# Start values and hand-back signalling for the x1 output, routing-list and accumulate semaphores, with the zeroing of the spare output rows moved to another queue

A Trainium2 kernel in raw Bass, reviewed for correctness before it was run.

## The reference

~~~python
import numpy as np
import jax
import jax.numpy as jnp
def _softmax(x, axis=-1):
    return jax.nn.softmax(x, axis=axis)
def _gelu(x):
    return jax.nn.gelu(x, approximate=True)
def _silu(x):
    return jax.nn.silu(x)
def _sigmoid(x):
    return jax.nn.sigmoid(x)
def _layernorm(x, axis=-1, eps=1e-05):
    m = jnp.mean(x, axis=axis, keepdims=True)
    v = jnp.var(x, axis=axis, keepdims=True)
    return (x - m) / jnp.sqrt(v + eps)
def _scatter_add(tgt, idx, src, axis=0):
    return tgt.at[idx].add(src)
def _segment_sum(src, seg, n):
    return jax.ops.segment_sum(src, seg, n)
kernel_name = 'mk_adaln_d1_jaxref_r4_f38356'
def setup_inputs(seed: int=0):
    np.random.seed(seed)
    _w = jnp.asarray
    def _L0_attn_setup():
        import jax, jax.numpy as jnp
        import numpy as np
        HEADS = 16
        DIM_HEAD = 64
        SCALE = DIM_HEAD ** (-0.5)
        key = jax.random.key(seed)
        k1, k2, k3 = jax.random.split(key, 3)
        B, N, D = (4, 1024, 256)
        inner = HEADS * DIM_HEAD
        x = jax.random.normal(k1, (B, N, D), dtype=jnp.float32)
        w_qkv = jax.random.normal(k2, (D, 3 * inner), dtype=jnp.float32) * D ** (-0.5)
        w_out = jax.random.normal(k3, (inner, D), dtype=jnp.float32) * inner ** (-0.5)
        b_out = jnp.zeros((D,), dtype=jnp.float32)
        return {'x': x, 'w_qkv': w_qkv, 'w_out': w_out, 'b_out': b_out}
    _L0_attn_in = _L0_attn_setup()
    def _L0_ffn_setup():
        import jax, jax.numpy as jnp
        import numpy as np
        B, S, F, E, K = (4, 256, 256, 8, 2)
        H = 4 * F
        key = jax.random.key(seed)
        ks = jax.random.split(key, 7)
        def xavier(k, shape):
            fan_in, fan_out = (shape[-2], shape[-1])
            scale = jnp.sqrt(6.0 / (fan_in + fan_out))
            return jax.random.uniform(k, shape, jnp.float32, -scale, scale)
        return {'x': jax.random.normal(ks[0], (B, S, F), jnp.float32), 'Wg': xavier(ks[1], (F, E)), 'bg': jnp.zeros((E,), jnp.float32), 'W1': xavier(ks[2], (E, F, H)), 'b1': jnp.zeros((E, H), jnp.float32), 'W2': xavier(ks[3], (E, H, F)), 'b2': jnp.zeros((E, F), jnp.float32)}
    _L0_ffn_in = _L0_ffn_setup()
    _L0_c = _w((lambda *s: np.random.randn(*s).astype(np.float32) * 0.05)(1, 256))
    _L0_wmod = _w((lambda *s: np.random.randn(*s).astype(np.float32) * 0.05)(256, 6 * 256) * 256 ** (-0.5))
    _d = {'L0_attn_x': _L0_attn_in['x'], 'L0_attn_w_qkv': _L0_attn_in['w_qkv'], 'L0_attn_w_out': _L0_attn_in['w_out'], 'L0_attn_b_out': _L0_attn_in['b_out'], 'L0_ffn_Wg': _L0_ffn_in['Wg'], 'L0_ffn_bg': _L0_ffn_in['bg'], 'L0_ffn_W1': _L0_ffn_in['W1'], 'L0_ffn_b1': _L0_ffn_in['b1'], 'L0_ffn_W2': _L0_ffn_in['W2'], 'L0_ffn_b2': _L0_ffn_in['b2'], 'L0_c': _L0_c, 'L0_wmod': _L0_wmod}
    _x0 = _d['L0_attn_x']
    _d['L0_attn_x'] = jax.random.normal(jax.random.fold_in(jax.random.key(seed), 1), (1, 4096, 256), dtype=_x0.dtype)
    del _x0
    return _d
def reference(L0_attn_x, L0_attn_w_qkv, L0_attn_w_out, L0_attn_b_out, L0_ffn_Wg, L0_ffn_bg, L0_ffn_W1, L0_ffn_b1, L0_ffn_W2, L0_ffn_b2, L0_c, L0_wmod):
    def _L0_attn_ref(x, w_qkv, w_out, b_out):
        import jax, jax.numpy as jnp
        import numpy as np
        HEADS = 16
        DIM_HEAD = 64
        SCALE = DIM_HEAD ** (-0.5)
        B, N, D = x.shape
        inner = HEADS * DIM_HEAD
        qkv = x @ w_qkv
        q, k, v = jnp.split(qkv, 3, axis=-1)
        def to_heads(t):
            return t.reshape(B, N, HEADS, DIM_HEAD).transpose(0, 2, 1, 3)
        q, k, v = (to_heads(q), to_heads(k), to_heads(v))
        q = jax.nn.softmax(q * SCALE, axis=-1)
        k = jax.nn.softmax(k, axis=-2)
        context = jnp.einsum('bhnd,bhne->bhde', q, k)
        out = jnp.einsum('bhde,bhnd->bhne', context, v)
        out = out.transpose(0, 2, 1, 3).reshape(B, N, inner)
        return out @ w_out + b_out
    def _L0_ffn_ref(x, Wg, bg, W1, b1, W2, b2):
        import jax, jax.numpy as jnp
        import numpy as np
        B, S, F, E, K = (4, 256, 256, 8, 2)
        H = 4 * F
        gate_probs = jax.nn.softmax(x @ Wg + bg, axis=-1)
        k = K
        _, top_idx = jax.lax.top_k(gate_probs, k)
        expert_mask = jax.nn.one_hot(top_idx, gate_probs.shape[-1], dtype=gate_probs.dtype).sum(-2)
        selected = gate_probs * expert_mask
        selected = selected / (selected.sum(-1, keepdims=True) + 1e-08)
        h = jax.nn.gelu(jnp.einsum('bsf,efh->bseh', x, W1) + b1)
        expert_out = jnp.einsum('bseh,ehf->bsef', h, W2) + b2[None, None]
        return jnp.einsum('bsef,bse->bsf', expert_out, selected)
    x = L0_attn_x
    mod = (_silu(L0_c) @ L0_wmod).reshape(L0_c.shape[0], 6, 1, -1)
    sa, ca, ga, sb, cb, gb = (mod[:, 0], mod[:, 1], mod[:, 2], mod[:, 3], mod[:, 4], mod[:, 5])
    ga = (2 * (ga >= 0) - 1) * jnp.maximum(jnp.abs(ga), 0.25)
    gb = (2 * (gb >= 0) - 1) * jnp.maximum(jnp.abs(gb), 0.25)
    h = _layernorm(x, axis=-1) * (1 + ca) + sa
    x = x + ga * _L0_attn_ref(h, L0_attn_w_qkv, L0_attn_w_out, L0_attn_b_out)
    h = _layernorm(x, axis=-1) * (1 + cb) + sb
    x = x + gb * _L0_ffn_ref(h, L0_ffn_Wg, L0_ffn_bg, L0_ffn_W1, L0_ffn_b1, L0_ffn_W2, L0_ffn_b2)
    return x
_drawn_inputs = setup_inputs
def setup_inputs(seed=0):
    import zlib
    import numpy as np
    out = dict(_drawn_inputs(seed))
    spreads = {'L0_attn_b_out': (0.0, 0.32),
     'L0_ffn_bg': (0.0, 0.504),
     'L0_ffn_b1': (0.0, 0.512),
     'L0_ffn_b2': (0.0, 0.417)}
    factors = {}
    for name, (base, spread) in spreads.items():
        noise = np.random.default_rng([zlib.crc32(name.encode()), seed]).standard_normal(out[name].shape)
        drawn = base * np.exp(spread * noise) if base else spread * noise
        out[name] = jnp.asarray(drawn.astype(out[name].dtype))
    for name, factor in factors.items():
        out[name] = (out[name] * factor).astype(out[name].dtype)
    return out
~~~

## The kernel before

This version deadlocked:

~~~text
DeadlockException: Deadlock detected!
simulate(): machine quiescent with 8 timeline(s) still parked — deadlock:
  core 0 I-1214: parked on SemWait { wait: SyncWait { sync_type: semaphore, id: 120, ant_name: Some("s_var"), wait_mode: sem_ge_reg, wait_value: None, wait_reg: Some("Activation_tmp_1211") }, receive_overhead_ns: 8 }
  core 0 I-1216: parked on DeviceAcquire { device: Engine { engine: Activation, component: WAIT_STAGE }, role: OTHER, parts: DeviceParts { mask: 65535, mode: 0 } }
  core 0 I-1218: parked on DeviceAcquire { device: Engine { engine: Activation, component: WAIT_STAGE }, role: OTHER, parts: DeviceParts { mask: 65535, mode: 0 } }
  core 0 I-146: parked on SemWait { wait: SyncWait { sync_type: semaphore, id: 154, ant_name: Some("s_x1"), wait_mode: sem_ge_imm, wait_value: Some(6), wait_reg: None }, receive_overhead_ns: 0 }
  core 0 I-517: parked on SemWait { wait: SyncWait { sync_type: semaphore, id: 165, ant_name: Some("s_spot"), wait_mode: sem_ge_reg, wait_value: None, wait_reg: Some("Pool_tmp_514") }, receive_overhead_ns: 8 }
  core 0 I-5267: parked on SemWait { wait: SyncWait { sync_type: semaphore, id: 157, ant_name: Some("s_row"), wait_mode: sem_ge_reg, wait_value: None, wait_reg: Some("PE_tmp_5248") }, receive_overhead_ns: 12 }
  core 0 I-6337: parked on SemWait { wait: SyncWait { sync_type: semaphore, id: 155, ant_name: Some("s_x1out0"), wait_mode: sem_ge_reg, wait_value: None, wait_reg: Some("DVE_tmp_2654") }, receive_overhead_ns: 11 }
[cut]
~~~

Parts that the change does not touch are left out, as marked.

~~~python
from contextlib import ExitStack
import concourse.bass as bass
from concourse import mybir
F32 = mybir.dt.float32
F32R = mybir.dt.float32r
BF16 = mybir.dt.bfloat16
I32 = mybir.dt.int32
ALU = mybir.AluOpType
ACT = mybir.ActivationFunctionType
AX = mybir.AxisListType.X
P = 128
N = 4096
D = 256
C = D // P
HD = 1024
J = HD // P
DH = 64
TILES = N // P
ST = 4
SBN = TILES // ST
STOK = ST * P
E = 8
FH = 1024
M = FH // P
GT = 8
GROUPS = TILES // GT
BT = 256
BI = BT // P
CAP = N + BT
ROW = D + E + 1
MAXB = N // BT
EPS = 1e-5
SCALE = DH ** -0.5
BIG = 3.0e38
def bc(ap, axis, shape):
    return ap.unsqueeze(axis).to_broadcast(shape)
class Link:
# ... lines 38 to 43 left out
    def link_apart(self, ins, turn):
        self.link(ins)
        self.eng.sem_inc(turn, 1)
    def enter(self, reg):
        self.reg = reg
# ... lines 49 to 56 left out
def adaln_block(nc, x, w_qkv, w_out, b_out, Wg, bg, W1, b1, W2, b2, cvec, wmod, out):
    ctx = ExitStack()
    with ctx:
        def sb(name, shape, dt, stack=ctx):
            return stack.enter_context(nc.sbuf_tensor(name, shape, dt))
        def sem(name):
            return ctx.enter_context(nc.semaphore(name))
        ps = ctx.enter_context(nc.psum_tensor("ps", [P, 8, 512], F32))
# ... lines 65 to 88 left out
        blocks = sb("blocks", [P, E], I32)
        pad_id = sb("pad_id", [P, BI], I32)
        y_w = sb("y_w", [P, BI, E], F32)
        y_id = sb("y_id", [P, BI], I32)
        ctx_acc = sb("ctx_acc", [P, J, P], F32)
        k_sum = sb("k_sum", [P, J], F32)
# ... lines 95 to 138 left out
        b2_bc = sb("b2_bc", [P, E, D], F32, b_stack)
        listed = sb("listed", [P, BI, ROW], F32, b_stack)
        pad = sb("pad", [P, BI, ROW], F32, b_stack)
        bb_stack = ExitStack()
        ctx_n = sb("ctx_n", [P, J, P], F32, bb_stack)
# ... lines 144 to 173 left out
        w2_lo.append(sb("w2_lo1", [P, M, D], F32R, c_stack))
        xT_full = sb("xT_full", [P, C, BT], F32, c_stack)
        xT_hi = sb("xT_hi", [P, C, BT], F32R, c_stack)
        xT_lo = sb("xT_lo", [P, C, BT], F32R, c_stack)
        hid = sb("hid", [P, M, BT], F32, c_stack)
        hid_hi = sb("hid_hi", [P, M, BT], F32R, c_stack)
        hid_lo = sb("hid_lo", [P, M, BT], F32R, c_stack)
        y = sb("y", [P, BI, D], F32, c_stack)
        c_stack.close()
        b_stack.close()
        lists = nc.dram_tensor("lists", [E * CAP, ROW], F32).ap()
        h_store = nc.dram_tensor("h_store", [SBN, 2, P, C, STOK], F32).ap()
# ... lines 186 to 201 left out
        s_wlqk = sem("s_wlqk")
        s_wvT = sem("s_wvT")
        s_wvTc = sem("s_wvTc")
        s_x = sem("s_x")
        s_var = sem("s_var")
        s_rs = sem("s_rs")
        s_xn = sem("s_xn")
        s_xt = sem("s_xt")
        s_hhi = sem("s_hhi")
        s_hlo = sem("s_hlo")
        s_hk = sem("s_hk")
        s_hst = sem("s_hst")
        s_kt = sem("s_kt")
        s_nm = sem("s_nm")
        s_ke = sem("s_ke")
        s_al = sem("s_al")
        s_kT = sem("s_kT")
        s_khi = sem("s_khi")
        s_klo = sem("s_klo")
        s_ctx = sem("s_ctx")
        s_acc = sem("s_acc")
        s_q = sem("s_q")
        s_qs = sem("s_qs")
        s_qe = sem("s_qe")
        s_qr = sem("s_qr")
        s_qn = sem("s_qn")
        s_qhi = sem("s_qhi")
        s_qlo = sem("s_qlo")
        s_ctxn = sem("s_ctxn")
        s_cw = sem("s_cw")
        s_cwc = sem("s_cwc")
        s_fold = sem("s_fold")
        s_foldr = sem("s_foldr")
        s_xb = [sem(f"s_xb{i}") for i in range(2)]
        s_hb = [sem(f"s_hb{i}") for i in range(2)]
        s_at = sem("s_at")
        s_x1 = sem("s_x1")
        s_x1out = [sem(f"s_x1out{i}") for i in range(2)]
        s_row = sem("s_row")
        s_rT = sem("s_rT")
        s_rTc = sem("s_rTc")
        s_lg = sem("s_lg")
        s_lgs = sem("s_lgs")
        s_pe = sem("s_pe")
        s_ch = sem("s_ch")
        s_rk = sem("s_rk")
        s_spot = sem("s_spot")
        s_list = [sem(f"s_list{i}") for i in range(2)]
        s_counts = sem("s_counts")
        s_pad = sem("s_pad")
        s_padw = sem("s_padw")
        s_zero = sem("s_zero")
        s_b2 = sem("s_b2")
        s_wraw = sem("s_wraw")
        s_whi = sem("s_whi")
        s_wlo = sem("s_wlo")
        s_rows = sem("s_rows")
        s_meta = sem("s_meta")
        s_bt = sem("s_bt")
        s_bhi = sem("s_bhi")
        s_blo = sem("s_blo")
        s_f1 = sem("s_f1")
        s_gelu = sem("s_gelu")
        s_hid = sem("s_hid")
        s_f2 = sem("s_f2")
        s_y = sem("s_y")
        s_added = sem("s_added")
        s_done = sem("s_done")
        s_turn = sem("s_turn")
        s_turn_dve = sem("s_turn_dve")
        s_turn_pe = sem("s_turn_pe")
        s_turn_pool = sem("s_turn_pool")
        s_dve = sem("s_dve")
        s_pool = sem("s_pool")
        TWO = 2
        FOUR = 4
        ONE = 1
        DMA2 = 32
        LISTED = 16 * 2 * GT
        G_END = 2 * LISTED
        CREDIT = 16
        KT, TR, CX = 4, 6, 7
        AT, RT, LG, RK = 0, 2, 4, 6
        XTB, Y0 = 4, 5
        x_t = x.rearrange("a (t p) d -> p (a t) d", p=P)
        out_t = out[0:N, :].rearrange("(t p) d -> p t d", p=P)
        def three(pairs):
            ops = [(a, b) for (ah, al), (bh, bl) in pairs for a, b in ((ah, bh), (ah, bl), (al, bh))]
            return [(a, b, i == 0, i == len(ops) - 1) for i, (a, b) in enumerate(ops)]
        def superblocks(eng, body):
            with eng.Fori(0, SBN - 2) as s:
                body(s, True, True)
            body(SBN - 2, True, False)
            body(SBN - 1, False, False)
        def experts(eng, reg, body):
            def one(e, par, last):
                nb = eng.value_load(blocks[0:1, bass.ds(e, 1)], min_val=1, max_val=MAXB)
                body(e, par, nb, last)
            with eng.Fori(0, E // 2 - 1) as ep:
                one(ep * 2, 0, False)
                one(ep * 2 + 1, 1, False)
            one(E - 2, 0, False)
            one(E - 1, 1, True)
        def block_counter(eng, name):
            reg = eng.alloc_register(name)
            eng.reg_mov(reg, 0)
            return reg
        def now(eng, reg):
            return eng.snap(reg, min_val=0, max_val=N // BT * 2 + E)
        block = ctx.enter_context(nc.Block())
        @block.sync
        def _(sp):
            def wait_reg(s, value):
                sp.wait_ge(s, value)
                sp.sem_inc(s_turn, 1)
            sp.dma_start(c_rows[:, :], cvec.rearrange("a (c p) -> (a c) p", p=P)).then_inc(s_c, 16)
            sp.dma_start(b1_rows[:, :], b1.rearrange("e (m p) -> (e m) p", p=P)).then_inc(s_c, 16)
            sp.dma_start(x_in[:, :, :], x_t[:, 0:ST, :]).then_inc(s_x, 16)
            sp.dma_start(wmod_sb[:, :, :], wmod.rearrange("(c p) n -> p c n", p=P)).then_inc(s_wmod, 16)
            sp.dma_start(wqk_raw[:, :, :], w_qkv[:, 0:2 * HD].rearrange("(c p) n -> p c n", p=P)).then_inc(s_wqk, 16)
            sp.dma_start(bo_bc[:, :], b_out.partition_broadcast(P)).then_inc(s_small, 16)
            sp.dma_start(bg_bc[:, :], bg.partition_broadcast(P)).then_inc(s_small, 16)
            sp.dma_start(wg_raw[:, :, :], Wg.rearrange("(c p) e -> p c e", p=P)).then_inc(s_small, 16)
            sp.dma_start(wv_raw[:, :, :], w_qkv[:, 2 * HD:3 * HD].rearrange("(c p) n -> p c n", p=P)).then_inc(s_fold_in, 16)
            sp.dma_start(wout_sb[:, :, :], w_out.rearrange("(j p) n -> p j n", p=P)).then_inc(s_fold_in, 16)
            def spread(s, load_next, reuse):
                if load_next:
                    wait_reg(s_xn, s + 1)
                    sp.dma_start(x_in[:, :, :], x_t[:, bass.ds((s + 1) * ST, ST), :]).then_inc(s_x, 16)
                if reuse:
                    wait_reg(s_kt, (s - 1) * J)
                wait_reg(s_hlo, (s + 1) * C)
                if s is 0 or s is 1:
                    par = s
                else:
                    par = s & 1
                sp.dma_start(h_k[:, bass.ds(par, 1), :, :, :].rearrange("p a b c t -> p (a b c t)").bitcast(F32),
                             h_q[:, :, :, :].rearrange("p b c t -> p (b c t)").bitcast(F32)).then_inc(s_hk, 16)
                sp.dma_start(h_store[bass.ds(s, 1), :, :, :, :].rearrange("a b p c t -> p (a b) (c t)"),
                             h_q[:, :, :, :].rearrange("p b c t -> p b (c t)").bitcast(F32)).then_inc(s_hst, 16)
            spread(0, True, False)
            spread(1, True, False)
            with sp.Fori(2, SBN - 1) as s:
                spread(s, True, True)
            spread(SBN - 1, False, True)
            sp.wait_ge(s_ctx, SBN * J + TWO)
            sp.wait_ge(s_acc, SBN * J + TWO)
            sp.wait_ge(s_qlo, TILES)
            sp.wait_ge(s_al, SBN * J)
            sp.wait_ge(s_hk, 16 * SBN)
            sp.wait_ge(s_hst, 16 * SBN)
            def load_group(g):
                par = g % 2
                if g >= 2:
                    sp.wait_ge(s_row, (g - 1) * GT)
                    sp.wait_ge(s_at, (g - 1) * GT)
                for part in range(2):
                    for u in range(2):
                        sp.dma_start(h_b[:, par, part, u, :, :].rearrange("p c t -> p (c t)").bitcast(F32),
                                     h_store[2 * g + u, part, :, :, :].rearrange("p c t -> p (c t)")).then_inc(s_hb[par], 16)
                sp.dma_start(x_b[:, par, :, :], x_t[:, g * GT:(g + 1) * GT, :]).then_inc(s_xb[par], 16)
            load_group(0)
            sp.dma_start(w1_raw[:, :, :], W1[0, :, :].rearrange("(c p) n -> p c n", p=P)).then_inc(s_wraw, 16)
            sp.dma_start(w2_raw[:, :, :], W2[0, :, :].rearrange("(m p) n -> p m n", p=P)).then_inc(s_wraw, 16)
            sp.dma_start(b2_bc[:, :, :].rearrange("p e d -> p (e d)"), b2.rearrange("e d -> (e d)").partition_broadcast(P)).then_inc(s_b2, 16)
            load_group(1)
            sp.wait_ge(s_pad, 2)
            sp.dma_start(out[N:N + BT, :].rearrange("(p i) d -> p i d", i=BI), pad[:, :, 0:D]).then_inc(s_zero, 16)
            for g in range(GROUPS):
                if 1 <= g < GROUPS - 1:
                    load_group(g + 1)
                for half in range(2):
                    sp.wait_ge(s_x1, g * GT + half * 4 + 4 + TWO)
                    t0 = g * GT + half * 4
                    sp.dma_start(out_t[:, t0:t0 + 4, :], x1[:, half * 4:half * 4 + 4, :]).then_inc(s_x1out[half], 16)
            sp.wait_ge(s_counts, 1)
            with sp.Fori(0, E) as e:
                n = sp.value_load(counts[0:1, bass.ds(e, 1)], min_val=0, max_val=N)
                sp.dma_start(lists[bass.ds(e * CAP + n, BT), :].rearrange("(p i) c -> p i c", i=BI), pad[:, :, :]).then_inc(s_padw, 16)
            sp.wait_ge(s_padw, 16 * E)
            for par in range(2):
                sp.wait_ge(s_list[par], G_END + CREDIT)
            g = block_counter(sp, "g_sp")
            def load_rows(e, b):
                gv = now(sp, g)
                wait_reg(s_meta, gv + ONE)
                wait_reg(s_bt, gv + ONE)
                sp.dma_start(listed[:, :, :], lists[bass.ds(e * CAP + b * BT, BT), :].rearrange("(p i) c -> p i c", i=BI)).then_inc(s_rows, 16)
                sp.reg_add(g, g, 1)
            def expert(e, par, nb, last):
                if not last:
                    wait_reg(s_wlo, e + 1)
                    sp.dma_start(w1_raw[:, :, :], W1[bass.ds(e + 1, 1), :, :].rearrange("a (c p) n -> p (a c) n", p=P)).then_inc(s_wraw, 16)
                    sp.dma_start(w2_raw[:, :, :], W2[bass.ds(e + 1, 1), :, :].rearrange("a (m p) n -> p (a m) n", p=P)).then_inc(s_wraw, 16)
                with sp.Fori(0, nb) as b:
                    load_rows(e, b)
            experts(sp, g, expert)
            load_rows(0, 0)
            sp.wait_ge(s_done, 1)
            for half in range(2):
                sp.wait_ge(s_x1out[half], 16 * GROUPS + CREDIT)
            sp.wait_ge(s_zero, 16)
        @block.gpsimd
        def _(pool):
            for s in s_list:
                pool.sem_inc(s, CREDIT)
            pool.sem_inc(s_added, DMA2)
            pool.memset(ident[:, :], 0.0).then_inc(s_pool, 1)
            pool.memset(before_bf[:, :], 1.0).then_inc(s_pool, 1)
            pool.wait_ge(s_pool, 2)
            pool.affine_select(out=ident[:, :], in_=ident[:, :], compare_op=ALU.not_equal, fill=1.0,
                               base=0, pattern=[[-1, P]], channel_multiplier=1).then_inc(s_const, 1)
            pool.affine_select(out=before_bf[:, :], in_=before_bf[:, :], compare_op=ALU.is_gt, fill=0.0,
                               base=0, pattern=[[1, P]], channel_multiplier=-1).then_inc(s_const, 1)
            pool.memset(ones_bf[:, :], 1.0).then_inc(s_const, 1)
            pool.iota(lane[:, :], pattern=[[-1, E]], base=E, channel_multiplier=0,
                      allow_small_or_imprecise_dtypes=True).then_inc(s_const, 1)
            pool.iota(list_start[:, :], pattern=[[CAP, E]], base=0, channel_multiplier=0,
                      allow_small_or_imprecise_dtypes=True).then_inc(s_const, 1)
            pool.iota(list_next[:, :], pattern=[[CAP, E]], base=0, channel_multiplier=0,
                      allow_small_or_imprecise_dtypes=True).then_inc(s_const, 1)
            pool.iota(token_of[:, :], pattern=[[P, GT]], base=0, channel_multiplier=1,
                      allow_small_or_imprecise_dtypes=True).then_inc(s_const, 1)
            pool.iota(pad_id[:, :], pattern=[[1, BI]], base=N, channel_multiplier=BI).then_inc(s_const, 1)
            pool.wait_ge(s_whqk, 1)
            pool.tensor_tensor(wqk_lo[:, :, 0:HD], wqk_raw[:, :, 0:HD], wqk_hi[:, :, 0:HD].bitcast(F32), ALU.subtract).then_inc(s_wlqk, 1)
            with pool.Fori(0, SBN) as s:
                for i in range(ST):
                    pool.wait_ge(s_qr, s * ST + (i + 1))
                    qe = q_exp[:, i % 2, :].rearrange("p (h d) -> p h d", d=DH)
                    pool.tensor_tensor(qe, qe, bc(q_rec[:, i % 2, :], 2, [P, 2 * J, DH]), ALU.mult).then_inc(s_qn, 1)
                    pool.wait_ge(s_qhi, s * ST + (i + 1))
                    qh = q_hl[:, bass.ds(s & 1, 1), i, :, :, :].rearrange("p a j l d -> p (a j) l d")
                    pool.tensor_tensor(qh[:, :, 1, :], q_exp[:, i % 2, :].rearrange("p (j d) -> p j d", d=P),
                                       qh[:, :, 0, :].bitcast(F32), ALU.subtract).then_inc(s_qlo, 1)
            with pool.Fori(0, GROUPS // 2) as gg:
                for par in range(2):
                    pool.wait_ge(s_spot, gg * 2 + (par + 1 + TWO))
                    pool.sem_inc(s_turn_pool, 1)
                    for i in range(GT):
                        for k in range(2):
                            pool.indirect_dma_start(lists[:, :], bass.IndirectOffsetOnAxis(ap=spot_i[:, par, i, k:k + 1], axis=0),
                                                    rows[:, par, i, :], None).then_inc(s_list[par], 16)
            for half in range(2):
                pool.wait_ge(s_x1out[half], 16 * GROUPS + CREDIT)
            pool.wait_ge(s_zero, 16)
            pool.wait_ge(s_counts, 1)
            g = block_counter(pool, "g_pool")
            def expert(e, par, nb, last):
                if not last:
                    pool.wait_ge(s_whi, e * 2 + 3)
                    pool.tensor_tensor(w1_lo[1 - par][:, :, :], w1_raw[:, :, :], w1_hi[1 - par][:, :, :].bitcast(F32), ALU.subtract).then_inc(s_pool, 1)
                    pool.wait_ge(s_whi, e * 2 + 4)
                    pool.tensor_tensor(w2_lo[1 - par][:, :, :], w2_raw[:, :, :], w2_hi[1 - par][:, :, :].bitcast(F32), ALU.subtract).then_inc(s_wlo, 1)
                with pool.Fori(0, nb) as b:
                    gv = now(pool, g)
                    for i in range(BI):
                        pool.wait_ge(s_y, gv * 2 + (i + 1 + TWO))
                        pool.wait_ge(s_added, gv * 32 + (16 * i + DMA2))
                        pool.sem_inc(s_turn_pool, 1)
                        pool.indirect_dma_start(out[:, :], bass.IndirectOffsetOnAxis(ap=y_id[:, i:i + 1], axis=0),
                                                y[:, i, :], None, compute_op=ALU.add).then_inc(s_added, 16)
                    pool.reg_add(g, g, 1)
            experts(pool, g, expert)
            pool.wait_ge(s_added, now(pool, g) * 32 + DMA2)
            pool.sem_inc(s_done, 1)
        @block.scalar
        def _(act):
            act.sem_inc(s_ke, TWO)
            act.sem_inc(s_rTc, TWO)
            act.sem_inc(s_gelu, FOUR)
            def inverse_root(y, v, count):
                act.wait_ge(s_var, count)
                act.activation(y, v, ACT.Ln).then_inc(s_ln, 1)
                act.wait_ge(s_ln, count)
                act.activation(y, y, ACT.Exp, scale=-0.5).then_inc(s_rs, 1)
            def h_hi(s, c, buffers_used):
                act.wait_ge(s_xt, s * C + (c + 1))
                if buffers_used and c == 0:
                    act.wait_ge(s_q, s * ST)
                    act.wait_ge(s_hk, s * 16)
                    act.wait_ge(s_hst, s * 16)
                act.activation(h_q[:, 0, c, :], ps[:, c, :], ACT.Identity, bias=modc[:, 0, c:c + 1],
                               scale=modc[:, 1, c:c + 1]).then_inc(s_hhi, 1)
            def q_e(s, i):
                act.wait_ge(s_qs, s * ST + (i + 1))
                act.activation(q_exp[:, i % 2, :], q_exp[:, i % 2, :], ACT.Exp, scale=SCALE).then_inc(s_qe, 1)
            def q_hi(s, i):
                act.wait_ge(s_qn, s * ST + (i + 1))
                qh = q_hl[:, bass.ds(s & 1, 1), i, :, :, :].rearrange("p a j l d -> p (a j) l d")
                act.activation(qh[:, :, 0, :], q_exp[:, i % 2, :].rearrange("p (j d) -> p j d", d=P), ACT.Copy).then_inc(s_qhi, 1)
            inverse_root(ln_y[:, :], ln_v[:, :], 1)
            act.wait_ge(s_cTc, 1)
            act.activation(silu_t[:, :], silu_c[:, :], ACT.Exp, scale=-1.0).then_inc(s_silu_e, 1)
            act.wait_ge(s_modr, 1)
            for c in range(C):
# ... lines 498 to 557 left out
            def block_hi(n):
                act.wait_ge(s_bt, n + 1 + ONE)
                for c in range(C):
                    last = act.activation(xT_hi[:, c, :], ps[:, XTB, c * BT:(c + 1) * BT], ACT.Identity,
                                          bias=modc[:, 2, c:c + 1], scale=modc[:, 3, c:c + 1])
                last.then_inc(s_bhi, 1)
            block_hi(0)
            def expert(e, par, nb, last):
                with act.Fori(0, nb) as b:
                    gv = now(act, g)
                    for k in range(M // 2):
                        act.wait_ge(s_f1, gv * 4 + (k + 1))
                        act.wait_ge(s_hid, gv * 4 + (k + 1))
                        for m in (2 * k, 2 * k + 1):
                            ins = act.activation(hid[:, m, :], ps[:, k, (m % 2) * BT:(m % 2 + 1) * BT], ACT.Gelu_apprx_tanh,
                                                 bias=b1_col[:, bass.ds(e, 1), m])
                        ins.then_inc(s_gelu, 1)
# ... lines 575 to 578 left out
        def _(dve):
            chain = Link(dve, s_dve)
            link = chain.link
            for s in (s_klo, s_acc, s_x1, s_lgs, s_spot, s_y):
                dve.sem_inc(s, TWO)
            dve.sem_inc(s_hid, FOUR)
            dve.sem_inc(s_meta, ONE)
            def newton(r, y, v, t):
                link(dve.tensor_tensor(t, y, y, ALU.mult))
# ... lines 588 to 590 left out
            def variance(s):
# ... lines 592 to 595 left out
                if not (isinstance(s, int) and s == 0):
                    dve.wait_ge(s_xn, s)
                    dve.sem_inc(s_turn_dve, 1)
                for t in range(ST):
                    last = dve.bn_aggr(ln_a[:, t, :], ln_s[:, t, :])
# ... lines 601 to 744 left out
            dve.memset(chosen_bf[:, GT:GT + 1, :], 0.0)
            link(dve.memset(pad[:, :, :], 0.0))
            dve.wait_ge(s_const, 8)
            dve.tensor_copy(pad[:, :, ROW - 1].bitcast(I32), pad_id[:, :]).then_inc(s_pad, 1)
            dve.sem_inc(s_pad, 1)
            dve.wait_ge(s_fold, 1)
            link(dve.tensor_tensor(fold[:, :, :], ps[:, 4:6, 0:D], bc(gates[:, 0, :], 1, [P, C, D]), ALU.mult))
            link(dve.tensor_copy(fold_hi[:, :, :], fold[:, :, :]))
            dve.tensor_tensor(fold_lo[:, :, :], fold[:, :, :], fold_hi[:, :, :].bitcast(F32), ALU.subtract).then_inc(s_foldr, 1)
            def tile(gg, par, i):
                t = gg * 2 * GT + (par * GT + i)
                dve.wait_ge(s_at, t + 1)
                link(dve.tensor_tensor(x1[:, i, :], ps[:, AT + i % 2, 0:D], x_b[:, par, i, :], ALU.add))
                dve.sem_inc(s_x1, 1)
                chain.link_apart(dve.bn_stats(bn_s[:, :], x1[:, i, :]), s_turn_dve)
                link(dve.bn_aggr(bn_a[:, i, :], bn_s[:, :]))
                dve.tensor_scalar(bn_v[:, i:i + 1], bn_a[:, i, 1:2], EPS, None, ALU.add).then_inc(s_var, 1)
            def tile_rows(gg, par, i):
                dve.wait_ge(s_rs, gg * 2 * GT + (par * GT + i + 1 + SBN))
                one = slice(i, i + 1)
                newton(bn_r[:, one], bn_y[:, one], bn_v[:, one], bn_t[:, one])
                dve.tensor_scalar(rows[:, par, i, 0:D], x1[:, i, :], bn_a[:, i, 0:1], bn_r[:, one], ALU.subtract, ALU.mult).then_inc(s_row, 1)
            def route(gg, par):
                shape = [P, GT, E]
                g = gg * 2 + par
                dve.wait_ge(s_lg, (g + 1) * GT + TWO)
                link(dve.tensor_tensor(probs[:, :, :], ps[:, LG + par, 0:GT * E].rearrange("p (t e) -> p t e", e=E),
                                       bc(bg_bc[:, :], 1, shape), ALU.add))
                link(dve.tensor_reduce(red[:, :], probs[:, :, :], AX, ALU.max))
                dve.tensor_tensor(probs[:, :, :], probs[:, :, :], bc(red[:, :], 2, shape), ALU.subtract).then_inc(s_lgs, 1)
                dve.wait_ge(s_pe, g + 1)
                link(dve.tensor_reduce(red[:, :], probs[:, :, :], AX, ALU.add))
                link(dve.reciprocal(red[:, :], red[:, :]))
                link(dve.tensor_tensor(probs[:, :, :], probs[:, :, :], bc(red[:, :], 2, shape), ALU.mult))
                for k, p in ((0, probs), (1, rest)):
                    link(dve.tensor_reduce(red[:, :], p[:, :, :], AX, ALU.max))
                    link(dve.tensor_tensor(cand[:, :, :], p[:, :, :], bc(red[:, :], 2, shape), ALU.is_equal))
                    link(dve.tensor_tensor(cand[:, :, :], cand[:, :, :], bc(lane[:, :], 1, shape), ALU.mult))
                    link(dve.tensor_reduce(red[:, :], cand[:, :, :], AX, ALU.max))
                    link(dve.tensor_tensor(pick[:, k, :, :], cand[:, :, :], bc(red[:, :], 2, shape), ALU.is_equal))
                    if k == 0:
                        link(dve.scalar_tensor_tensor(rest[:, :, :], pick[:, 0, :, :], -4.0, probs[:, :, :], ALU.mult, ALU.add))
                link(dve.tensor_tensor(chosen[:, :, :], pick[:, 0, :, :], pick[:, 1, :, :], ALU.add))
                dve.tensor_copy(chosen_bf[:, 0:GT, :], chosen[:, :, :]).then_inc(s_ch, 1)
                dve.wait_ge(s_ch, g + 1)
                link(dve.tensor_tensor(chosen[:, :, :], probs[:, :, :], chosen[:, :, :], ALU.mult))
                link(dve.tensor_reduce(red[:, :], chosen[:, :, :], AX, ALU.add))
                link(dve.tensor_scalar(red[:, :], red[:, :], 1e-8, None, ALU.add))
                link(dve.reciprocal(red[:, :], red[:, :]))
                dve.tensor_tensor(rows[:, par, :, D:D + E], chosen[:, :, :], bc(red[:, :], 2, shape), ALU.mult)
                link(dve.tensor_copy(rows[:, par, :, ROW - 1].bitcast(I32), token_of[:, :]))
                link(dve.tensor_scalar(token_of[:, :], token_of[:, :], float(GT * P), None, ALU.add))
                dve.wait_ge(s_rk, g + 1)
                link(dve.tensor_tensor(spot[:, :, :], ps[:, RK + par, 0:GT * E].rearrange("p (t e) -> p t e", e=E),
                                       bc(list_next[:, :], 1, shape), ALU.add))
                link(dve.tensor_tensor(list_next[:, :], list_next[:, :], ps[:, RK + par, GT * E:(GT + 1) * E], ALU.add))
                for k in range(2):
                    link(dve.tensor_tensor(cand[:, :, :], spot[:, :, :], pick[:, k, :, :], ALU.mult))
                    link(dve.tensor_reduce(spot_k[:, k, :], cand[:, :, :], AX, ALU.add))
                dve.tensor_copy(spot_i[:, par, :, :].rearrange("p t k -> p k t"), spot_k[:, :, :]).then_inc(s_spot, 1)
            chain.end()
            with dve.Fori(0, GROUPS // 2) as gg:
                for par in range(2):
                    chain.begin()
                    dve.wait_ge(s_xb[par], gg * 16 + 16)
                    dve.wait_ge(s_list[par], gg * LISTED + CREDIT)
                    link(dve.tensor_tensor(x_b[:, par, :, :], x_b[:, par, :, :], bc(bo_bc[:, :], 1, [P, GT, D]), ALU.add))
                    for i in range(GT):
                        if i % 4 == 0:
                            dve.wait_ge(s_x1out[i // 4], gg * 32 + (16 * par + CREDIT))
                        tile(gg, par, i)
                        if i:
                            tile_rows(gg, par, i - 1)
                    tile_rows(gg, par, GT - 1)
                    route(gg, par)
                    chain.end()
            chain.begin()
            dve.wait_ge(s_b2, 16)
            dve.tensor_tensor(b2_bc[:, :, :], b2_bc[:, :, :], bc(gates[:, 1, :], 1, [P, E, D]), ALU.mult)
            def w_hi(par):
                dve.tensor_copy(w1_hi[par][:, :, :], w1_raw[:, :, :]).then_inc(s_whi, 1)
                link(dve.tensor_tensor(w2_raw[:, :, :], w2_raw[:, :, :], bc(gates[:, 1, :], 1, [P, M, D]), ALU.mult))
                dve.tensor_copy(w2_hi[par][:, :, :], w2_raw[:, :, :]).then_inc(s_whi, 1)
            link(dve.tensor_tensor(counts_f[:, :], list_next[:, :], list_start[:, :], ALU.subtract))
            link(dve.tensor_copy(counts[:, :], counts_f[:, :]))
            link(dve.tensor_scalar(counts_f[:, :], counts_f[:, :], float(BT - 1), None, ALU.add))
            link(dve.tensor_copy(blocks[:, :], counts_f[:, :]))
            link(dve.tensor_scalar(blocks[:, :], blocks[:, :], BT.bit_length() - 1, None, ALU.arith_shift_right))
            link(dve.tensor_scalar(blocks[:, :], blocks[:, :], 1, None, ALU.max))
            dve.sem_inc(s_counts, 1)
            dve.wait_ge(s_wraw, 32)
            w_hi(0)
            dve.wait_ge(s_whi, 2)
            dve.tensor_tensor(w1_lo[0][:, :, :], w1_raw[:, :, :], w1_hi[0][:, :, :].bitcast(F32), ALU.subtract)
            dve.tensor_tensor(w2_lo[0][:, :, :], w2_raw[:, :, :], w2_hi[0][:, :, :].bitcast(F32), ALU.subtract).then_inc(s_wlo, 1)
            g = block_counter(dve, "g_dve")
            for par in range(2):
                dve.wait_ge(s_list[par], G_END + CREDIT)
                dve.wait_ge(s_x1out[par], 16 * GROUPS + CREDIT)
            def block_lo(n):
                dve.wait_ge(s_bhi, n + 1)
                if not isinstance(n, int):
                    dve.wait_ge(s_blo, n)
                for c in range(C):
                    last = dve.tensor_scalar(xT_full[:, c, :], ps[:, XTB, c * BT:(c + 1) * BT], modc[:, 3, c:c + 1],
                                             modc[:, 2, c:c + 1], ALU.mult, ALU.add)
                link(last)
                dve.tensor_tensor(xT_lo[:, :, :], xT_full[:, :, :], xT_hi[:, :, :].bitcast(F32), ALU.subtract).then_inc(s_blo, 1)
            block_lo(0)
            chain.end()
            def expert(e, par, nb, last_expert):
                if not last_expert:
                    chain.begin()
                    dve.wait_ge(s_wraw, e * 32 + 64)
                    dve.wait_ge(s_f2, now(dve, g) * 2 + TWO)
                    w_hi(1 - par)
                    chain.end()
                with dve.Fori(0, nb) as b:
                    chain.begin()
                    gv = now(dve, g)
                    for k in range(M // 2):
                        dve.wait_ge(s_gelu, gv * 4 + (k + 1 + FOUR))
                        if k == 0:
                            dve.wait_ge(s_f2, gv * 2 + TWO)
                        m = slice(2 * k, 2 * k + 2)
                        link(dve.tensor_copy(hid_hi[:, m, :], hid[:, m, :]))
                        dve.tensor_tensor(hid_lo[:, m, :], hid[:, m, :], hid_hi[:, m, :].bitcast(F32), ALU.subtract).then_inc(s_hid, 1)
                        if k == 0:
                            dve.wait_ge(s_rows, gv * 16 + 16)
                            dve.wait_ge(s_added, gv * 32 + DMA2)
                            dve.tensor_copy(y_w[:, :, :], listed[:, :, D:D + E])
                            dve.tensor_copy(y_id[:, :], listed[:, :, ROW - 1].bitcast(I32)).then_inc(s_meta, 1)
                    def rows_out(i):
                        dve.wait_ge(s_f2, gv * 2 + (i + 1 + TWO))
                        dve.wait_ge(s_added, gv * 32 + (16 * i + 16))
                        link(dve.tensor_tensor(y[:, i, :], ps[:, Y0 + i, 0:D], b2_bc[:, bass.ds(e, 1), :].rearrange("p a d -> p (a d)"), ALU.add))
                        dve.tensor_scalar(y[:, i, :], y[:, i, :], y_w[:, i, bass.ds(e, 1)], None, ALU.mult).then_inc(s_y, 1)
                    rows_out(0)
                    block_lo(gv + 1)
                    rows_out(1)
                    chain.end()
                    dve.reg_add(g, g, 1)
            experts(dve, g, expert)
        @block.tensor
        def _(pe):
            for s in (s_kT, s_ctx, s_lg, s_f2):
                pe.sem_inc(s, TWO)
            pe.sem_inc(s_bt, ONE)
            pe.wait_ge(s_const, 1)
            pe.wait_ge(s_c, 32)
# ... lines 895 to 1042 left out
            def block_T(n):
                pe.wait_ge(s_rows, n * 16 + 16)
                for c in range(C):
                    for i in range(BI):
                        last = pe.transpose(ps[:, XTB, c * BT + i * P:c * BT + (i + 1) * P], listed[:, i, c * P:(c + 1) * P], ident[:, :])
                last.then_inc(s_bt, 1)
            block_T(0)
            def expert(e, par, nb, last_expert):
                pe.wait_ge(s_wlo, e + 1)
                pe.sem_inc(s_turn_pe, 1)
                with pe.Fori(0, nb) as b:
                    gv = now(pe, g)
                    pe.wait_ge(s_blo, gv + 1)
                    for m in range(M):
# ... lines 1057 to 1060 left out
                        for w, a, st, sp_ in three([((w1_hi[par][:, c, col], w1_lo[par][:, c, col]), (xT_hi[:, c, :], xT_lo[:, c, :])) for c in range(C)]):
                            last = pe.matmul(ps[:, k, (m % 2) * BT:(m % 2 + 1) * BT], w, a, start=st, stop=sp_)
                        if m % 2:
                            last.then_inc(s_f1, 1)
# ... lines 1065 to 1078 left out
_INS = ['L0_attn_x', 'L0_attn_w_qkv', 'L0_attn_w_out', 'L0_attn_b_out', 'L0_ffn_Wg', 'L0_ffn_bg', 'L0_ffn_W1',
        'L0_ffn_b1', 'L0_ffn_W2', 'L0_ffn_b2', 'L0_c', 'L0_wmod']
def kernel(**inputs):
# ... lines 1082 to 1087 left out
    for name in _INS:
        a = _np.ascontiguousarray(inputs[name])
        arrays[f"in_{name}"] = a
        args.append(nc.dram_tensor(f"in_{name}", a.shape, _mybir.dt.from_np(a.dtype), kind="ExternalInput").ap())
    args.append(nc.dram_tensor("out", (N + BT, D), _mybir.dt.float32, kind="ExternalOutput").ap())
# ... lines 1093 to 1096 left out
~~~

## The change

The change gives `s_x1out` the starting credit that its waits already assume, so that the vector engine can write `x1` for the first group. It takes hand-made credits off the semaphores that Pool's DMAs raise. A separate `s_free` pair tells the vector engine when `rows` and `spot_i` may be reused. The spare output rows are now zeroed by two Pool DMAs whose completions supply the base count of 32 on `s_added`, which makes `s_zero` unnecessary.

~~~diff
--- before.py
+++ after.py
@@ -246,12 +246,12 @@
         s_ch = sem("s_ch")
         s_rk = sem("s_rk")
         s_spot = sem("s_spot")
         s_list = [sem(f"s_list{i}") for i in range(2)]
+        s_free = [sem(f"s_free{i}") for i in range(2)]
         s_counts = sem("s_counts")
         s_pad = sem("s_pad")
         s_padw = sem("s_padw")
-        s_zero = sem("s_zero")
         s_b2 = sem("s_b2")
         s_wraw = sem("s_wraw")
         s_whi = sem("s_whi")
         s_wlo = sem("s_wlo")
@@ -313,8 +313,10 @@
         def _(sp):
             def wait_reg(s, value):
                 sp.wait_ge(s, value)
                 sp.sem_inc(s_turn, 1)
+            for s in s_x1out:
+                sp.sem_inc(s, CREDIT)
             sp.dma_start(c_rows[:, :], cvec.rearrange("a (c p) -> (a c) p", p=P)).then_inc(s_c, 16)
             sp.dma_start(b1_rows[:, :], b1.rearrange("e (m p) -> (e m) p", p=P)).then_inc(s_c, 16)
             sp.dma_start(x_in[:, :, :], x_t[:, 0:ST, :]).then_inc(s_x, 16)
             sp.dma_start(wmod_sb[:, :, :], wmod.rearrange("(c p) n -> p c n", p=P)).then_inc(s_wmod, 16)
@@ -365,9 +367,8 @@
             sp.dma_start(w2_raw[:, :, :], W2[0, :, :].rearrange("(m p) n -> p m n", p=P)).then_inc(s_wraw, 16)
             sp.dma_start(b2_bc[:, :, :].rearrange("p e d -> p (e d)"), b2.rearrange("e d -> (e d)").partition_broadcast(P)).then_inc(s_b2, 16)
             load_group(1)
             sp.wait_ge(s_pad, 2)
-            sp.dma_start(out[N:N + BT, :].rearrange("(p i) d -> p i d", i=BI), pad[:, :, 0:D]).then_inc(s_zero, 16)
             for g in range(GROUPS):
                 if 1 <= g < GROUPS - 1:
                     load_group(g + 1)
                 for half in range(2):
@@ -379,9 +380,9 @@
                 n = sp.value_load(counts[0:1, bass.ds(e, 1)], min_val=0, max_val=N)
                 sp.dma_start(lists[bass.ds(e * CAP + n, BT), :].rearrange("(p i) c -> p i c", i=BI), pad[:, :, :]).then_inc(s_padw, 16)
             sp.wait_ge(s_padw, 16 * E)
             for par in range(2):
-                sp.wait_ge(s_list[par], G_END + CREDIT)
+                sp.wait_ge(s_list[par], G_END)
             g = block_counter(sp, "g_sp")
             def load_rows(e, b):
                 gv = now(sp, g)
                 wait_reg(s_meta, gv + ONE)
@@ -399,14 +400,12 @@
             load_rows(0, 0)
             sp.wait_ge(s_done, 1)
             for half in range(2):
                 sp.wait_ge(s_x1out[half], 16 * GROUPS + CREDIT)
-            sp.wait_ge(s_zero, 16)
         @block.gpsimd
         def _(pool):
-            for s in s_list:
-                pool.sem_inc(s, CREDIT)
-            pool.sem_inc(s_added, DMA2)
+            for s in s_free:
+                pool.sem_inc(s, 1)
             pool.memset(ident[:, :], 0.0).then_inc(s_pool, 1)
             pool.memset(before_bf[:, :], 1.0).then_inc(s_pool, 1)
             pool.wait_ge(s_pool, 2)
             pool.affine_select(out=ident[:, :], in_=ident[:, :], compare_op=ALU.not_equal, fill=1.0,
@@ -441,12 +440,17 @@
                     for i in range(GT):
                         for k in range(2):
                             pool.indirect_dma_start(lists[:, :], bass.IndirectOffsetOnAxis(ap=spot_i[:, par, i, k:k + 1], axis=0),
                                                     rows[:, par, i, :], None).then_inc(s_list[par], 16)
+                    if par == 1:
+                        for q in range(2):
+                            pool.wait_ge(s_list[q], gg * LISTED + LISTED)
+                            pool.sem_inc(s_free[q], 1)
             for half in range(2):
                 pool.wait_ge(s_x1out[half], 16 * GROUPS + CREDIT)
-            pool.wait_ge(s_zero, 16)
             pool.wait_ge(s_counts, 1)
+            for i in range(BI):
+                pool.dma_start(out[N + i * P:N + (i + 1) * P, :], pad[:, i, 0:D]).then_inc(s_added, 16)
             g = block_counter(pool, "g_pool")
             def expert(e, par, nb, last):
                 if not last:
                     pool.wait_ge(s_whi, e * 2 + 3)
@@ -806,9 +810,9 @@
             with dve.Fori(0, GROUPS // 2) as gg:
                 for par in range(2):
                     chain.begin()
                     dve.wait_ge(s_xb[par], gg * 16 + 16)
-                    dve.wait_ge(s_list[par], gg * LISTED + CREDIT)
+                    dve.wait_ge(s_free[par], gg + 1)
                     link(dve.tensor_tensor(x_b[:, par, :, :], x_b[:, par, :, :], bc(bo_bc[:, :], 1, [P, GT, D]), ALU.add))
                     for i in range(GT):
                         if i % 4 == 0:
                             dve.wait_ge(s_x1out[i // 4], gg * 32 + (16 * par + CREDIT))
@@ -838,9 +842,9 @@
             dve.tensor_tensor(w1_lo[0][:, :, :], w1_raw[:, :, :], w1_hi[0][:, :, :].bitcast(F32), ALU.subtract)
             dve.tensor_tensor(w2_lo[0][:, :, :], w2_raw[:, :, :], w2_hi[0][:, :, :].bitcast(F32), ALU.subtract).then_inc(s_wlo, 1)
             g = block_counter(dve, "g_dve")
             for par in range(2):
-                dve.wait_ge(s_list[par], G_END + CREDIT)
+                dve.wait_ge(s_list[par], G_END)
                 dve.wait_ge(s_x1out[par], 16 * GROUPS + CREDIT)
             def block_lo(n):
                 dve.wait_ge(s_bhi, n + 1)
                 if not isinstance(n, int):
~~~

## The check

The check is the build for the chip, then a run in the instruction-level simulator with its race detector on. The run must end, and the outputs must be finite and agree with the reference within bounds. The ways it can end:

A. it passes
B. a data race: two accesses to the same memory (SBUF, PSUM or DRAM) that nothing orders, a PSUM bank conflict among them
C. a semaphore race: a wait that different increments can meet, or an increment or clear that is not ordered with a wait and can change what the wait sees
D. deadlock or hang: instructions wait on each other for ever, whether the build finds the cycle, the simulator stops, or the run times out
E. NaN or inf turns up in an output or on the way
F. wrong values: finite, but they differ from the reference by more than the check allows
G. a read of memory that was never written or still holds another tile's data, or an access out of bounds
H. the build refuses the kernel: no space, an operand or instruction that the hardware rules do not allow, or a check of the builder such as low-precision accumulation
I. the chip stops the program with an error

## The review, before the run

**`s_x1out` (the earlier deadlock).** SP now runs `sp.sem_inc(s, CREDIT)` before any of its DMAs.
- DVE waits for `gg * 32 + (16 * par + CREDIT)`, which is 16, 32, 48, 64 over the four groups. The count is 16 plus 16 per finished store, so each wait needs exactly the stores of the earlier groups.
- The next store on the same half is issued only after `s_x1` rises. That happens after DVE passed its wait, so two stores never share the semaphore in flight.
- The final waits are 16*4+16 = 80, and 16+64 = 80 arrives.
- The Trainium skill's DMA page advises that a DMA semaphore be 0 at first use. Here it holds 16, but the credit precedes the DMAs in SP's program order. This is a small risk.

**`s_list` and `s_free`.** `LISTED` is 256 and `G_END` is 512.
- Each parity issues 16 scatters of 16 per trip, over two trips, giving 512. SP and DVE now wait for `G_END` without credit, which matches.
- Pool waits for `gg * LISTED + LISTED`, 256 and then 512. Each is the full total issued so far, so no partial mix of the 16 DMAs can satisfy it.
- `s_free` starts at 1 and becomes 2 after trip 0. DVE waits for `gg + 1`, 1 and then 2.
- Pool's trip 0 needs only `s_spot` from DVE's two groups of trip 0, so there is no cycle.
- `rows` and `spot_i` are rewritten only after their scatters have finished reading.

**`s_added`.** Two zeroing DMAs give 32 = `DMA2`.
- Pool's first add waits for 32, its second for 48, and block gv for `gv * 32 + 32`. All accumulates are therefore serial and follow the zeroing.
- The stores of rows 0..N-1 are covered by Pool's wait for 80.
- The doubtful wait is `rows_out(0)` at gv = 0, which asks for only 16 while two unordered DMAs feed the semaphore. DVE has already passed `dve.wait_ge(s_added, gv * 32 + DMA2)` in the k = 0 step, so both DMAs are known complete.
- The final wait is `now(pool, g) * 32 + DMA2`. It precedes `s_done`, so dropping SP's `s_zero` wait loses nothing.

**`pad`.** DVE's linked memset comes long before `s_counts`, and Pool waits for `s_counts` before its DMAs. Only columns 0:D are read, and the id column lies outside them. Shapes are [128, 256] on both sides, and N + 2*128 = N + BT covers every spare row.

**Deadlock in the expert phase.** Pool's zeroing needs `s_counts`, which DVE raises before it waits on `s_added`. `s_wlo`, `s_whi` and `s_wraw` step as e+1, 2e+3/2e+4 and 32e+64, matching their producers. The extra `load_rows(0, 0)` feeds the last look-ahead `block_lo(gv + 1)`. No cycle found.

**`lists`.** Scatters write ranks below n, and pad rows go to n..n+255 within `CAP`. SP does not wait for the scatters before writing the pad rows. The addresses are disjoint, so this matters only if indirect writes are judged by the whole tensor.

**SBUF reuse.** DVE and Pool wait for the last `x1` stores before touching phase-C buffers. ACT's first `xT_hi` write is ordered through `s_rows`, which covers the scatters but not visibly the `x1` stores. It would matter only if `xT_hi` overlays `x1`; the layout and ACT's intervening waits are not shown.

**Numerics and initialisation.** All 265 columns of `rows` and `pad` are written. Row indices stay below 2^24. Pad rows carry weight 0. The changed lines alter no arithmetic.

**PSUM.** The banks are unchanged. Phase C enters banks 0–6 only after `s_counts`, hence after every route.

**Least trusted place.** The hand-over into the expert phase: the waits around `block_hi(0)` and the unordered traffic on `lists`. The earlier run stopped before reaching either.

Chances: A 46%, B 16%, C 13%, D 8%, E 2%, F 7%, G 4%, H 3%, I 1%.

Forecast: A

## The result

The version passed the check.

## Why

**The earlier deadlock is removed by the credit on `s_x1out`.** In code order, SP's wait `sp.wait_ge(s_x1, g * GT + half * 4 + 4 + TWO)` stands before the store that raises `s_x1out[half]`. DVE's wait `dve.wait_ge(s_x1out[i // 4], gg * 32 + (16 * par + CREDIT))` stands before the `tile` calls that raise `s_x1`. For the first group SP needs 0 + 0 + 4 + 2 = 6, and DVE needs 16.

The failed run shows exactly this pair: SP parked on `s_x1` at `Some(6)` and DVE parked on `s_x1out0`. Neither could move first, because no printed line supplied the 16. The parked waits on `s_var`, `s_row` and `s_spot` are for work that depends on DVE.

SP now runs `sp.sem_inc(s, CREDIT)` at its start. DVE's waits are still 16, 32, 48 and 64, and the end waits need 16 * 4 + 16 = 80, which is exactly what arrives.

**`rows` and `spot_i` are reused safely.**
- Each parity issues 16 scatters of 16 per trip. Pool waits for `gg * LISTED + LISTED`, which is 256 and then 512. Both are full totals, so no mixture of partly finished DMAs can reach them.
- Only then does Pool run `pool.sem_inc(s_free[q], 1)`, and DVE's `dve.wait_ge(s_free[par], gg + 1)` holds back the rewrite.
- Without the starting `pool.sem_inc(s, 1)`, DVE would wait for 1 while Pool waited for `s_spot` from DVE. That would be the same kind of cycle again (not run).
- Removing the credit from `s_list` required the end waits to become `G_END` = 512. Left at 528, they would never be met (not run).

**The spare rows are zeroed before they are accumulated into.**
- The two zeroing DMAs bring `s_added` to 32, which is `DMA2`. Pool's first add waits for `gv * 32 + (16 * i + DMA2)`, or 32, so both must have landed. Every later add waits for the one before it.
- With the old `pool.sem_inc(s_added, DMA2)` kept beside these DMAs, the 32 that the first add waits for would no longer show that the zeroing was complete (not run).
- In block 0, DVE's wait for 16 in `rows_out(0)` could be met by either DMA. It follows the wait for `gv * 32 + DMA2` in the `k == 0` step, so it decides nothing.
- `pad` is set long before `s_counts`, which Pool waits for before reading it.

**The end of the output is covered.** SP dropped its wait on `s_zero`, but `s_done` follows Pool's `pool.wait_ge(s_added, now(pool, g) * 32 + DMA2)`. That total includes the zeroing.

**What the evidence leaves open.** All parts of the change ran together. The two runs do not show whether moving the zeroing, or replacing the `s_list` credit by `s_free`, was needed, because the earlier run stopped before any scatter or accumulate was issued. The pad-row writes and scatters into `lists` are unordered but go to disjoint rows by the counts. The pass shows no complaint there. Whether `xT_hi` and `x1` overlap at all is not in the printed lines.

## On a chip

The Trainium skill's page "DMA: Bandwidth & Descriptors" asks that a DMA semaphore be 0 at its first DMA use, while `s_x1out` already holds 16 when its first store is issued; a simulator pass does not settle how a chip takes that. The rule rests on that page and the starting value on the code; no chip run is shown.

## The review in hindsight

The forecast of A was right. The deciding step was to count every changed semaphore in real numbers: `s_x1out` to 80, `s_list` to 512 with the credit gone from both sides, `s_free` from 1 to the needed 2, and `s_added` from 32. It also saw that the weak wait for 16 in `rows_out(0)` comes after DVE has already waited for 32, which closes the most plausible semaphore race in the new code.

The 46% for A goes with two suspicions it left open, besides the small risk it named on the `s_x1out` credit: the traffic on `lists`, and a possible overlay of `xT_hi` on `x1`. On the first, it had already shown from the counts that the addresses are disjoint, since scatters stay below `n` and pad rows start at `n`; its remaining doubt, how indirect writes are judged, was not settled by anything printed before the run. The second turns on lines left out above, so leaving both open was fair. It found no false fault.

## What to carry to other kernels

When a wait includes a starting credit, find the line that supplies it (for a semaphore that DMAs raise, weigh the rule under On a chip). A missing credit on a hand-back semaphore lets producer and consumer each wait for the other on the first trip, as the deadlocked run showed. When a credit is removed or replaced by real DMA completions, redo the sum for every wait on that semaphore, the end waits included. With several DMAs in flight on one semaphore, do not rely on a wait below the full total issued so far, and check that no later DMA on that semaphore can be issued before the counted ones have landed; the Trainium skill's page "DMA: Bandwidth & Descriptors" explains that intermediate values do not say which data has landed.
